# A change to a kernel

A Trainium2 kernel in raw Bass. Each change is traced through the code before it is run; then its result is given, and at the end why.

## The inputs

The reference program's inputs, by name, type and shape:

~~~text
x: float32 [4, 1024, 256]
ctx_1024: float32 [4, 64, 256]
mask_BxS2_bf0: bool [4, 64]
L0_attn_scaling: float32 [64]
L0_attn_qkv_w: float32 [1536, 256]
L0_attn_qkv_b: float32 [1536]
L0_attn_o_w: float32 [256, 1024]
L0_attn_o_b: float32 [256]
L0_xattn_Wq: float32 [256, 256]
L0_xattn_bq: float32 [256]
L0_xattn_Wkv: float32 [256, 512]
L0_xattn_bkv: float32 [512]
L0_xattn_Wout: float32 [256, 256]
L0_xattn_bout: float32 [256]
L0_ffn_signatures_raw: float32 [64, 256]
L0_ffn_knot_values: float32 [8]
L0_ffn_temperature: float32 [1]
L0_ffn_compress_w1: float32 [256, 64]
L0_ffn_compress_b1: float32 [64]
L0_ffn_compress_w2: float32 [64, 2]
L0_ffn_compress_b2: float32 [2]
L0_ffn_spline_w1: float32 [64, 2, 16]
L0_ffn_spline_b1: float32 [64, 16]
L0_ffn_spline_w2: float32 [64, 16, 1]
L0_ffn_spline_b2: float32 [64, 1]
L0_ffn_directions: float32 [64, 256]
L0_ffn_norm_gamma: float32 [256]
L0_ffn_norm_beta: float32 [256]
L0_ffn_output_scale: float32 [1]
~~~

## The kernel

This version passes the check below. Parts that the changes do not touch are left out, as marked.

~~~python
from contextlib import ExitStack
import concourse.bass as bass
from concourse import mybir
F32 = mybir.dt.float32
F32R = mybir.dt.float32r
U8 = mybir.dt.uint8
ALU = mybir.AluOpType
ACT = mybir.ActivationFunctionType
AX = mybir.AxisListType
P = 128
B, S, D = 4, 1024, 256
H, HD, KV = 16, 64, 4
CH = 512
NT = CH // P
CHUNKS = B * S // CH
PER_BATCH = S // CH
KC = D // P
KT = S // P
PAIRS = H // 2
UNITS = CHUNKS * PAIRS
SC = 64
XH = 16
XHD = D // XH
HB = P // XHD
CL, TPC = 8, 8
TILES = CL * TPC
GRID, COMP, KNOTS = 16, 64, 8
SMALL = 4 * GRID + 2
EPS = 1e-5
R_SOFTPLUS_0 = 1.442695041
EARLY, LATE = "early", "late"
PE, ACTE, DVE, POOL, SP = "tensor", "scalar", "vector", "gpsimd", "sync"
COLUMNS = [("q_bias", PAIRS), ("k_bias", KV // 2), ("bq2", KC), ("bk2", KC), ("scaling", 1), ("cb1", 1)]
ROWS = [("v_bias", KV * HD), ("o_bias", D), ("bout2", D), ("gamma", D), ("beta", D), ("cb2", 2), ("knots", KNOTS),
        ("temperature", 1), ("out_scale", 1)]
ROWS_N = sum(n for _, n in ROWS)
INPUTS = [
# ... lines 38 to 58 left out
class Queues:
    def __init__(self, nc, ctx):
        self.nc, self.ctx = nc, ctx
        self.semaphores, self.count = {}, {}
        self.queue = {e: [] for e in (PE, ACTE, DVE, POOL, SP)}
        self.waited = {e: {} for e in self.queue}
    def put(self, engine, stage, instruction, *tokens, dma=False):
        waits = []
        for token in tokens:
            if token is None:
                continue
            name, value = token
            if self.waited[engine].get(name, 0) < value:
                self.waited[engine][name] = value
                waits.append((name, value))
        token = None
        if stage is not None:
            if stage not in self.count:
                self.semaphores[stage] = self.ctx.enter_context(self.nc.semaphore(stage))
                self.count[stage] = 0
            self.count[stage] += 16 if dma else 1
            token = (stage, self.count[stage])
        self.queue[engine].append((waits, instruction, stage, 16 if dma else 1))
        return token
    def play(self, engine, eng):
        for waits, instruction, stage, by in self.queue[engine]:
            for name, value in waits:
                eng.wait_ge(self.semaphores[name], value)
            done = instruction(eng)
            if stage is not None:
                done.then_inc(self.semaphores[stage], by)
class Ring:
    def __init__(self, buffers):
        self.buffers, self.at = buffers, -1
        self.readers = [[] for _ in buffers]
    def take(self):
        self.at = (self.at + 1) % len(self.buffers)
        readers, self.readers[self.at] = self.readers[self.at], None
        assert readers is not None, "a buffer is taken before its readers are known"
        return self.at, self.buffers[self.at], readers
    def free(self, at, *tokens):
        self.readers[at] = list(tokens)
def build(nc, ins, out):
    with ExitStack() as ctx:
        q = Queues(nc, ctx)
        put = q.put
        pool_done = [None]
        def pool(stage, instruction, *tokens):
            pool_done[0] = put(POOL, stage, instruction, *tokens, pool_done[0])
            return pool_done[0]
        def sb(name, shape, dtype=F32):
            return ctx.enter_context(nc.sbuf_tensor(name, shape, dtype))
        def bank(name, banks=1):
            return ctx.enter_context(nc.psum_tensor(name, [P, banks * 512], F32))
# ... lines 113 to 122 left out
        def views(name, parts):
            tile, at, found = sb(name, [P, sum(n for _, n in parts)]), 0, []
            for _, n in parts:
                found.append(tile[:, at:at + n])
                at += n
            return tile, found
        columns, (q_bias, k_bias, bq2, bk2, scaling_column, cb1) = views("columns_sb", COLUMNS)
        rows_sb, (v_bias, o_bias, bout2, gamma, beta, cb2, knots, temperature, out_scale) = views("rows_sb", ROWS)
        minus_half = sb("minus_half", [P, NT])
        wq_hl = sb("wq_hl", [P, 2, KC, H * HD], F32R)
        wk_hl = sb("wk_hl", [P, 2, KC, KV * HD], F32R)
        wv_hl = sb("wv_hl", [P, 2, KC, KV * HD], F32R)
        wo = sb("wo", [P, PAIRS, D])
        x_in = sb("x_in", [P, NT, D])
        xT = Ring([sb(f"xT{i}", [P, 2, KC, CH], F32R) for i in range(3)])
        k_high = sb("k_high", [P, KV, S], F32R)
        k_low = sb("k_low", [P, KV, S], F32R)
        v_all = sb("v_all", [P, KT, KV * HD])
        q_hl = [sb(f"q_hl{i}", [P, 2, CH], F32R) for i in range(3)]
        q_max = [sb(f"q_max{i}", [P, 2, CH], F32R) for i in range(2)]
# ... lines 143 to 149 left out
        wout2 = sb("wout2", [P, KC, D])
        k2T = sb("k2T", [P, KC, B * SC])
        k2_block = sb("k2_block", [P, KC, HB, SC])
        v2_block = sb("v2_block", [P, B, XH // 2, 2, XHD])
        mask_add = sb("mask_add", [P, B * SC])
        route_w = sb("route_w", [P, KC, CL + TILES])
        cw1 = sb("cw1_sb", [P, KC, COMP])
        cw2 = sb("cw2_sb", [COMP, 2])
        table = sb("table", [TILES, SMALL + D])
        knot_step = sb("knot_step", [P, KNOTS - 1])
        inv_temp = sb("inv_temp", [P, 1])
        stats = sb("stats", [P, NT, 6])
        moments = sb("moments", [P, NT, 2])
        rstd = sb("rstd", [P, 2, NT])
        buf_a = sb("buf_a", [P, NT, D])
        buf_b = sb("buf_b", [P, NT, D])
        buf_c = sb("buf_c", [P, KC, CH])
        buf_d = sb("buf_d", [P, KC * CH])
        weights = Ring([sb(f"weights{i}", [P, CH]) for i in range(2)])
        row_stat = sb("row_stat", [P, 3, HB])
        p2T = sb("p2T", [P, 4, CH // 2])
        hT = p2T[0:COMP, 0:2, :].rearrange("p a b -> p (a b)")
        pickT = p2T[0:TILES, 2:4, :].rearrange("p a b -> p (a b)")
        route = sb("route", [P, NT, CL + TILES])
        comp = sb("comp", [P, 3, NT, 2])
        small = sb("small", [P, NT, SMALL])
        words = NT * CL * 8
        part = lambda n, size: buf_c[:, :, :].rearrange("p a b -> p (a b)")[:, n * words:n * words + size]
        gate = part(0, words).rearrange("p (k i c) -> p k i c", k=8, i=NT)
        intervals = part(1, words).rearrange("p (n k) -> p n k", k=KNOTS)
        picked_by = part(2, words).rearrange("p (i c t) -> p i c t", i=NT, c=CL)
        hidden = part(3, 2 * NT * GRID).rearrange("p (a i n) -> p a i n", a=2, i=NT)
        mag = sb("mag", [P, NT])
        def exp_set():
            put(ACTE, None, lambda e: e.preload_act_table_set("natural_log_exp_and_others"))
        exp_set()
        loads = {}
        def load(name, dst, src, *tokens):
            loads[name] = put(SP, f"load_{name}", lambda e: e.dma_start(dst, src), *tokens, dma=True)
            return loads[name]
        load("consts", consts[:, :], ins["consts"])
        def load_x(t, *tokens):
            rows = ins["x"][t * CH:(t + 1) * CH, :].rearrange("(i p) d -> p i d", p=P)
            return load("x_in", x_in[:, :, :], rows, *tokens)
        load_x(0)
        staged = heads_out[:, :, :].rearrange("p a b -> p (a b)")[:, 0:KC * (H + 2 * KV) * HD]
        staged = staged.rearrange("p (c n) -> p c n", c=KC)
        load("qkv_w", staged, ins["qkv_wT"].rearrange("(c p) n -> p c n", p=P))
        load("columns", columns[:, :], ins["columns"])
        load("setup_rows", buf_b[:, 2:4, :].rearrange("p a b -> p (a b)")[:, 0:D + HD], ins["setup_rows"].broadcast_to([P, D + HD]))
        bv2 = buf_b[:, 2, :]
        load("rows", rows_sb[:, :], ins["rows"].broadcast_to([P, ROWS_N]))
        ones_set = put(DVE, "setup_v", lambda e: e.memset(ones[:, :], 1.0))
        def fill(view, value):
            return pool("fills", lambda e: e.memset(view, value))
        half_set = fill(minus_half[:, :], -0.5)
        for i in range(2):
            fill(q_max[i][HD:P, :, :].bitcast(F32), 0.0)
            fill(minus_max[i][:, :, :], 0.0)
        fill(k_low[HD:P, :, :].bitcast(F32), 0.0)
        fill(k_low[HD:HD + 1, :, :].bitcast(F32), 1.0)
        filled = fill(v2_block[:, :, :, :, :], 0.0)
        def soft(k):
            return buf_c[:, :, :].rearrange("p a b -> p (a b)")[:, k * (HD + 1):(k + 1) * (HD + 1)]
        def vector(instruction, *tokens):
            return put(DVE, "softplus", instruction, *tokens)
        scaling, minus, least, e_, u_, log_u, u1 = [soft(k) for k in range(7)]
        g = vector(lambda e: e.tensor_copy(scaling[:, 0:HD], buf_b[:, 3, 0:HD]), loads["setup_rows"])
        g2 = vector(lambda e: e.tensor_copy(scaling[:, HD:HD + 1], scaling_column), loads["columns"])
        g = vector(lambda e: e.tensor_scalar(minus, scaling, -1.0, None, ALU.mult), g, g2)
        g = vector(lambda e: e.tensor_tensor(least, minus, scaling, ALU.min), g)
        g = put(ACTE, "softplus_exp", lambda e: e.activation(e_, least, ACT.Exp), g)
        g = vector(lambda e: e.tensor_scalar(u_, e_, 1.0, None, ALU.add), g)
        logged = put(ACTE, "softplus_ln", lambda e: e.activation(log_u, u_, ACT.Ln), g)
        rounded = vector(lambda e: e.tensor_scalar(u1, u_, -1.0, None, ALU.add), g)
        g = vector(lambda e: e.tensor_scalar(minus, u1, 1e-30, None, ALU.max), rounded)
        g = vector(lambda e: e.reciprocal(least, minus), g)
        g = vector(lambda e: e.tensor_tensor(minus, least, e_, ALU.mult), g)
        g = vector(lambda e: e.tensor_tensor(minus, minus, log_u, ALU.mult), g, logged)
        g = vector(lambda e: e.tensor_scalar(least, u1, 0.0, None, ALU.is_equal), g)
        g = vector(lambda e: e.tensor_tensor(least, least, e_, ALU.mult), g)
        g = vector(lambda e: e.tensor_tensor(minus, minus, least, ALU.add), g)
        g = vector(lambda e: e.scalar_tensor_tensor(
            out=least, in0=scaling, scalar=0.0, in1=minus, op0=ALU.max, op1=ALU.add), g)
        q_scale = minus
        scaled = vector(lambda e: e.tensor_scalar(q_scale, least, R_SOFTPLUS_0 / HD ** 0.5, None, ALU.mult), g)
        q_scaled = vector(lambda e: e.tensor_scalar(
            q_bias[:, :], q_bias[:, :], q_scale[:, HD:HD + 1], None, ALU.mult), scaled, loads["columns"])
        for c in range(KC):
            wq_scaled = staged[:, c, 0:H * HD].rearrange("p (h d) -> p h d", d=HD)
            q_weights = vector(lambda e, w=wq_scaled: e.tensor_tensor(
                w, w, q_scale[:, 0:HD].unsqueeze(1).broadcast_to([P, H, HD]), ALU.mult), scaled, loads["qkv_w"])
        split = {}
        for name, dst, at in (("q", wq_hl, 0), ("k", wk_hl, H * HD), ("v", wv_hl, (H + KV) * HD)):
            n = dst.shape[3]
            src = staged[:, :, at:at + n]
            high = put(DVE, "weights_high", lambda e, d=dst, s=src: e.tensor_copy(d[:, 0], s), loads["qkv_w"], q_weights)
            split[name] = put(DVE, "weights_low", lambda e, d=dst, s=src: e.tensor_tensor(
                d[:, 1], s, d[:, 0].bitcast(F32), ALU.subtract), high)
        norm_done = [None]
        def layer_norm(src, dst, *ready):
            tokens = []
            for i in range(NT):
                tokens.append(put(DVE, "bn_stats", lambda e, i=i: e.bn_stats(stats[:, i, :], src[:, i, :]),
                                  *ready, norm_done[0]))
            for i in range(NT):
                last = put(DVE, "bn_aggr", lambda e, i=i: e.bn_aggr(moments[:, i, :], stats[:, i, :]),
                           tokens[i], norm_done[0])
            add = pool("var_eps", lambda e: e.tensor_scalar(
                rstd[:, 0, :], moments[:, :, 1], EPS, None, ALU.add), last)
            root = pool("rstd", lambda e: e.tensor_tensor(
                rstd[:, 1, :], rstd[:, 0, :], minus_half[:, :], ALU.pow), add, half_set)
            yield LATE
            for i in range(NT):
                norm_done[0] = put(DVE, "normed", lambda e, i=i: e.tensor_scalar(
                    dst[:, i, :], src[:, i, :], moments[:, i, 0:1], rstd[:, 1, i:i + 1],
                    ALU.subtract, ALU.mult), root)
        def transposes(src, c, *ready):
            at, ps, free = misc.take()
            for i in range(NT):
                done = put(PE, "x_transposed" if i == NT - 1 else None, lambda e, i=i: e.transpose(
                    ps[:, i * P:(i + 1) * P], src[:, i, c * P:(c + 1) * P], ident), *ready, *free, loads["consts"])
            return at, ps, done
        x_ready, x_slot = {}, {}
        x_in_loaded = [loads["x_in"]]
        xT_readers = {}
        def prep(t):
            yield LATE
            yield from layer_norm(x_in, x_in, x_in_loaded[0])
            yield EARLY
            slot, buf, free = xT.take()
            x_slot[t] = (slot, buf)
            xT_readers[t] = []
            for c in range(KC):
                at, ps, done = transposes(x_in, c, norm_done[0])
                yield LATE
                high = put(ACTE, "xT_high", lambda e, ps=ps, c=c: e.activation(buf[:, 0, c, :], ps[:, :], ACT.Copy), done, *free)
                low = put(DVE, "xT_low", lambda e, ps=ps, c=c: e.tensor_tensor(
                    buf[:, 1, c, :], ps[:, :], buf[:, 0, c, :].bitcast(F32), ALU.subtract), done, high, *free)
                misc.free(at, low)
                if c < KC - 1:
                    yield EARLY
            x_ready[t] = low
            if t + 1 < CHUNKS:
                x_in_loaded[0] = load_x(t + 1, done)
        def three_products(ps_out, lhs, rhs, stage, *ready):
            terms = [(a, b, c) for c in range(KC) for a, b in ((0, 0), (0, 1), (1, 0))]
            for n, (a, b, c) in enumerate(terms):
                token = put(PE, stage if n == len(terms) - 1 else None, lambda e, a=a, b=b, c=c, n=n: e.matmul(
                    ps_out, lhs(a, c), rhs(b, c), start=n == 0, stop=n == len(terms) - 1), *ready)
            return token
        k_ready, v_ready = {}, {}
        k_read, v_read = {}, {}
        def project_k(b, half, c):
            t = b * PER_BATCH + c
            _, buf = x_slot[t]
            at, ps, free = misc.take()
            done = three_products(ps[:, :], lambda a, kc: wk_hl[:, a, kc, half * P:(half + 1) * P],
                                  lambda a, kc: buf[:, a, kc, :], "k_projected", *free, x_ready[t], split["k"])
            xT_readers[t].append(done)
            yield LATE
            cols = slice(c * CH, (c + 1) * CH)
            for head in range(2):
                g = 2 * half + head
                rows = slice(head * HD, (head + 1) * HD)
                for copy in range(2):
                    high = put(ACTE, "k_high", lambda e, g=g, r=rows, o=copy * HD: e.activation(
                        k_high[o:o + HD, g, cols], ps[r, :], ACT.Identity, bias=k_bias[r, half:half + 1]),
                        done, k_read.get(g), loads["columns"])
                low = put(DVE, "k_low", lambda e, g=g, r=rows: e.scalar_tensor_tensor(
                    out=k_low[0:HD, g, cols], in0=ps[r, :], scalar=k_bias[r, half:half + 1],
                    in1=k_high[r, g, cols].bitcast(F32), op0=ALU.add, op1=ALU.subtract), high)
                k_ready[b, g, c] = low
            misc.free(at, low)
        def project_v(b, half, c):
            t = b * PER_BATCH + c
            _, buf = x_slot[t]
            at, ps, free = misc.take()
            n = KV // 2 * HD
            for i in range(NT):
                done = three_products(
                    ps[:, i * n:(i + 1) * n], lambda a, kc, i=i: buf[:, a, kc, i * P:(i + 1) * P],
                    lambda a, kc: wv_hl[:, a, kc, half * n:(half + 1) * n], "v_projected", *free,
                    x_ready[t], split["v"])
            xT_readers[t].append(done)
            yield LATE
            token = put(DVE, "v_all", lambda e: e.tensor_tensor(
                v_all[:, c * NT:(c + 1) * NT, half * n:(half + 1) * n],
                ps[:, :].rearrange("p (i n) -> p i n", i=NT),
                v_bias[:, half * n:(half + 1) * n].unsqueeze(1).broadcast_to([P, NT, n]), ALU.add),
                done, loads["rows"], v_read.get(half))
            misc.free(at, token)
            v_ready[b, half, c] = token
        q_hl_ready, q_max_ready = {}, {}
        pass2_done, max_taken, shift_done = {}, {}, {}
# ... lines 345 to 350 left out
        def project_q(u):
            t, p = divmod(u, PAIRS)
            slot, buf = x_slot[t]
            dst = q_hl[u % 3]
            at, ps, free = misc.take()
            done = three_products(ps[:, :], lambda a, kc: wq_hl[:, a, kc, p * P:(p + 1) * P],
                                  lambda a, kc: buf[:, a, kc, :], "q_projected", *free, x_ready[t], split["q"])
            xT_readers[t].append(done)
            if p == PAIRS - 1:
# ... lines 360 to 362 left out
            for head in range(2):
                rows, other = slice(head * HD, (head + 1) * HD), slice((1 - head) * HD, (2 - head) * HD)
                high = put(ACTE, "q_high", lambda e, r=rows, h=head: e.activation(
                    dst[r, h, :], ps[r, :], ACT.Identity, bias=q_bias[r, p:p + 1]), done, q_scaled, old)
                low = put(DVE, "q_low", lambda e, r=rows, o=other, h=head: e.scalar_tensor_tensor(
                    out=dst[o, h, :], in0=ps[r, :], scalar=q_bias[r, p:p + 1], in1=dst[r, h, :].bitcast(F32),
# ... lines 369 to 476 left out
        def tail(t):
# ... lines 478 to 658 left out
            cal = [None]
            def calibrate(src, dst, *ready):
                flat = lambda k: gate[:, k].rearrange("p a b -> p (a b)")
                g = put(DVE, "gate", lambda e: e.tensor_scalar(
# ... lines 663 to 686 left out
            def picked(_):
                return picked_by[:, :, :, :].rearrange("p a b c -> p (a b) c")[:, :, 0:KNOTS - 1]
# ... lines 689 to 699 left out
            comp_ready = put(DVE, "tanh", lambda e: e.tensor_scalar(comp[:, 0], comp[:, 2], -2.0, 1.0, ALU.mult, ALU.add), z)
            def first_max(src, dst, ready):
                top = mag[:, :]
                g = put(DVE, "pick", lambda e: e.tensor_reduce(top, src, AX.X, ALU.max), ready)
                g = put(DVE, "pick", lambda e: e.tensor_tensor(
                    src, src, top.unsqueeze(2).broadcast_to([P, NT, CL]), ALU.is_equal), g)
                g = put(DVE, "pick", lambda e: e.tensor_tensor(
                    src, src, rank_row.unsqueeze(1).broadcast_to([P, NT, CL]), ALU.mult), g)
                g = put(DVE, "pick", lambda e: e.tensor_reduce(top, src, AX.X, ALU.max), g)
                return put(DVE, "pick", lambda e: e.tensor_tensor(
                    dst, src, top.unsqueeze(2).broadcast_to([P, NT, CL]), ALU.is_equal), g)
            yield from clusters
            cluster = first_max(gate[:, 3], gate[:, 4], cal[0])
            tiles = route[:, :, CL:].rearrange("p i (c t) -> p i c t", c=CL)
            g = put(DVE, "pick", lambda e: e.tensor_tensor(
                picked_by[:, :, :, :], tiles, gate[:, 4].unsqueeze(3).broadcast_to([P, NT, CL, TPC]), ALU.mult), cluster)
            g = put(DVE, "pick", lambda e: e.tensor_reduce(
                gate[:, 5], picked_by[:, :, :, :].rearrange("p i c t -> p i t c"), AX.X, ALU.add), g)
            yield LATE
            yield from calibrate(gate[:, 5], gate[:, 6], g)
            local = first_max(gate[:, 6], gate[:, 7], cal[0])
            g = put(DVE, "pick", lambda e: e.tensor_tensor(
                picked_by[:, :, :, :], gate[:, 4].unsqueeze(3).broadcast_to([P, NT, CL, TPC]),
                gate[:, 7].unsqueeze(2).broadcast_to([P, NT, CL, TPC]), ALU.mult), local)
            tail_free["route"] = g
            yield EARLY
            at, ps, free = misc.take()
            for i in range(NT):
                done = put(PE, "pickT" if i == NT - 1 else None, lambda e, i=i, ps=ps: e.transpose(
                    ps[0:TILES, i * P:(i + 1) * P], picked_by[:, i, :, :].rearrange("p c t -> p (c t)"), ident), *free, g)
            picks_read = done
            yield LATE
            pk = put(ACTE, "pickT_done", lambda e, ps=ps: e.activation(pickT, ps[0:TILES, :], ACT.Copy), done, tail_free["p2T"])
            misc.free(at, pk)
            yield EARLY
            directions = buf_d[:, :].rearrange("p (i d) -> p i d", i=NT)
            for i in range(NT):
# ... lines 737 to 742 left out
                yield LATE
                a1 = put(ACTE, "small", lambda e, i=i, ps=ps: e.activation(small[:, i, :], ps[:, 0:SMALL], ACT.Copy),
                         done, tail_free.get("small"))
                a2 = put(ACTE, "directions", lambda e, i=i, ps=ps: e.activation(
                    directions[:, i, :], ps[:, SMALL:SMALL + D], ACT.Copy), done, d_free)
                misc.free(at, a1, a2)
                yield EARLY if i < NT - 1 else LATE
            h0, h1 = hidden[:, 0], hidden[:, 1]
            by = lambda k: comp[:, 0, :, k:k + 1].broadcast_to([P, NT, GRID])
            g = put(DVE, "spline", lambda e: e.tensor_tensor(h0, small[:, :, 0:GRID], by(0), ALU.mult), a1, comp_ready)
            g2 = put(DVE, "spline", lambda e: e.tensor_tensor(h1, small[:, :, GRID:2 * GRID], by(1), ALU.mult), a1)
            g = put(DVE, "spline", lambda e: e.tensor_tensor(h0, h0, h1, ALU.add), g2)
            g = put(DVE, "spline", lambda e: e.tensor_tensor(h0, h0, small[:, :, 2 * GRID:3 * GRID], ALU.add), g)
            g = put(DVE, "spline", lambda e: e.scalar_tensor_tensor(
                out=h1, in0=h0, scalar=0.0, in1=small[:, :, 3 * GRID:4 * GRID], op0=ALU.max, op1=ALU.mult), g)
            g = put(DVE, "spline", lambda e: e.tensor_reduce(mag[:, :], h1, AX.X, ALU.add), g)
            g = put(DVE, "spline", lambda e: e.tensor_tensor(mag[:, :], mag[:, :], small[:, :, 4 * GRID], ALU.add), g)
            g = put(DVE, "spline", lambda e: e.tensor_scalar(mag[:, :], mag[:, :], out_scale[:, 0:1], None, ALU.mult),
                    g, loads["rows"])
            tail_free["small"] = tail_free["comp"] = g
            tail_free["c"] = [g, picks_read]
            for i in range(NT):
                y = put(DVE, "y", lambda e, i=i: e.scalar_tensor_tensor(
                    out=buf_b[:, i, :], in0=directions[:, i, :], scalar=mag[:, i:i + 1], in1=buf_b[:, i, :],
                    op0=ALU.mult, op1=ALU.add), g, a2)
            tail_free["d"] = y
            yield LATE
            yield from layer_norm(buf_b, buf_b, y)
            z = pool("gamma", lambda e: e.tensor_tensor(
                buf_b[:, :, :], buf_b[:, :, :], gamma[:, :].unsqueeze(1).broadcast_to([P, NT, D]), ALU.mult),
                norm_done[0], loads["rows"])
            z = pool("beta", lambda e: e.tensor_tensor(
                buf_b[:, :, :], buf_b[:, :, :], beta[:, :].unsqueeze(1).broadcast_to([P, NT, D]), ALU.add), z, loads["rows"])
            z = pool("x3", lambda e: e.tensor_tensor(buf_b[:, :, :], buf_b[:, :, :], buf_a[:, :, :], ALU.add), z)
            tail_free["a"] = z
            stored[t] = put(SP, "store", lambda e: e.dma_start(
                out[rows, :].rearrange("(i p) d -> p i d", p=P), buf_b[:, :, :]), z, dma=True)
        def run(generator):
            for _ in generator:
                pass
        run(prep(0))
        load("wo", wo[:, :, :], ins["o_wT"].rearrange("(j p) n -> p j n", p=P))
        run(prep(1))
        for half in range(2):
            for c in range(PER_BATCH):
                run(project_k(0, half, c))
                run(project_v(0, half, c))
        def setup_tail():
            nonlocal k2_ready, v2_ready, mask_ready, bq2_ready, route_w_ready, temp_ready
            load("wq2", wq2[:, :, :], ins["Wq"].rearrange("(c p) n -> p c n", p=P))
            load("wout2", wout2[:, :, :], ins["Wout"].rearrange("(c p) n -> p c n", p=P))
            wkv = buf_a[:, :, :].rearrange("p a b -> p (a b)").rearrange("p (c n) -> p c n", c=KC)
            load("wkv", wkv, ins["Wkv"].rearrange("(c p) n -> p c n", p=P))
            ctxT = buf_b[:, 0:2, :]
            load("ctxT", ctxT, ins["ctxT"].rearrange("(c p) n -> p c n", p=P))
            mask_words = buf_b[:, 3, HD:2 * HD].bitcast(mybir.dt.uint32)
            mask_u8 = buf_b[:, 3, HD:2 * HD].bitcast(U8)
            load("mask", mask_words, ins["mask"].broadcast_to([P, B * SC // 4]))
            load("sig", buf_c[:, :, 0:TILES], ins["sigT"].rearrange("(c p) n -> p c n", p=P))
            load("cw1", cw1[:, :, :], ins["cw1"].rearrange("(c p) n -> p c n", p=P))
            load("cw2", cw2[:, :], ins["cw2"])
            pad = fill(table[:, :], 0.0)
            parts = (("sw1", 0, 2 * GRID), ("sb1", 2 * GRID, GRID), ("sw2", 3 * GRID, GRID), ("sb2", 4 * GRID, 1),
                     ("directions", SMALL, D))
            for name, at, n in parts:
                table_ready.append(load(name, table[:, at:at + n], ins[name], pad))
            yield LATE
            yield LATE
            bq2_ready = put(DVE, "setup_v", lambda e: e.tensor_scalar(
                bq2[:, :], bq2[:, :], XHD ** -0.5, None, ALU.mult), loads["columns"])
            m = put(DVE, "setup_v", lambda e: e.tensor_copy(mask_add[:, :], mask_u8), loads["mask"])
            mask_ready = put(DVE, "setup_v", lambda e: e.tensor_scalar(
                mask_add[:, :], mask_add[:, :], -3e38, 3.0, ALU.mult, ALU.mult), m)
            yield EARLY
            for m_ in range(KC):
                at, ps, free = misc.take()
                for c in range(KC):
                    done = put(PE, "k2" if c else None, lambda e, m=m_, c=c, ps=ps: e.matmul(
                        ps[:, 0:B * SC], wkv[:, c, m * P:(m + 1) * P], ctxT[:, c, :], start=c == 0, stop=c == 1),
                        *free, loads["wkv"], loads["ctxT"])
                yield LATE
                k2_ready = put(ACTE, "k2T", lambda e, m=m_, ps=ps: e.activation(
                    k2T[:, m, :], ps[:, 0:B * SC], ACT.Identity, bias=bk2[:, m:m + 1]), done, loads["columns"])
                misc.free(at, k2_ready)
                yield EARLY
            for b in range(B):
                at, ps, free = misc.take()
                for hh in range(2):
                    for c in range(KC):
                        done = put(PE, "v2" if c else None, lambda e, b=b, c=c, hh=hh, ps=ps: e.matmul(
                            ps[hh * SC:(hh + 1) * SC, 0:D], ctxT[:, c, b * SC:(b + 1) * SC],
                            wkv[:, c, D:2 * D], start=c == 0, stop=c == 1), *free)
                tail_free["a"] = done
                yield LATE
                for hh in range(2):
                    r = slice(hh * SC, (hh + 1) * SC)
                    v2_ready = put(DVE, "v2_block", lambda e, b=b, hh=hh, r=r, ps=ps: e.tensor_tensor(
                        v2_block[r, b, :, hh, :], ps[r, 0:D].rearrange("p (j a n) -> p j a n", a=2, n=XHD)[:, :, hh, :],
                        bv2[r, :].rearrange("p (j a n) -> p j a n", a=2, n=XHD)[:, :, hh, :], ALU.add),
                        done, loads["setup_rows"], filled)
                misc.free(at, v2_ready)
                yield EARLY if b < B - 1 else LATE
            raw = buf_c[:, :, 0:TILES]
            tern, diff = buf_c[:, :, TILES:2 * TILES], buf_c[:, :, 2 * TILES:3 * TILES]
            g = put(DVE, "sigs", lambda e: e.tensor_scalar(diff, raw, -0.3, None, ALU.is_lt), loads["sig"])
            g2 = put(DVE, "sigs", lambda e: e.tensor_scalar(tern, raw, 0.3, None, ALU.is_gt), loads["sig"])
            g = put(DVE, "sigs", lambda e: e.tensor_tensor(tern, tern, diff, ALU.subtract), g2)
            g = put(DVE, "sigs", lambda e: e.tensor_tensor(diff, tern, raw, ALU.subtract), g)
            sig = route_w[:, :, CL:]
            g = put(DVE, "sigs", lambda e: e.tensor_tensor(sig, raw, diff, ALU.add), g)
            by_tile = sig.rearrange("p k (c t) -> p k t c", c=CL)
            total, negative = buf_c[:, :, 192:192 + CL], buf_c[:, :, 208:208 + CL]
            g = put(DVE, "sigs", lambda e: e.tensor_tensor(total, by_tile[:, :, 0, :], by_tile[:, :, 1, :], ALU.add), g)
            for i in range(2, TPC):
                g = put(DVE, "sigs", lambda e, i=i: e.tensor_tensor(total, total, by_tile[:, :, i, :], ALU.add), g)
            yield LATE
            g = put(DVE, "sigs", lambda e: e.tensor_scalar(negative, total, 0.0, None, ALU.is_lt), g)
            g = put(DVE, "sigs", lambda e: e.tensor_scalar(total, total, 0.0, None, ALU.is_gt), g)
            route_w_ready = put(DVE, "sigs", lambda e: e.tensor_tensor(
                route_w[:, :, 0:CL], total, negative, ALU.subtract), g)
            tail_free["c"] = [route_w_ready]
            g = put(DVE, "setup_v", lambda e: e.tensor_scalar(inv_temp[:, :], temperature, 1e-6, None, ALU.add), loads["rows"])
            g = put(DVE, "setup_v", lambda e: e.reciprocal(mag[:, 0:1], inv_temp[:, :]), g)
            g = put(DVE, "setup_v", lambda e: e.tensor_scalar(inv_temp[:, :], mag[:, 0:1], -1.0, None, ALU.mult), g)
            temp_ready = put(DVE, "setup_v", lambda e: e.tensor_tensor(
                knot_step[:, :], knots[:, 1:KNOTS], knots[:, 0:KNOTS - 1], ALU.subtract), g, loads["rows"])
        k2_ready = v2_ready = mask_ready = bq2_ready = route_w_ready = temp_ready = None
        table_ready = []
        Q_AHEAD, MAX_AHEAD, SHIFT_AHEAD, PV_BEHIND, FINISH_BEHIND = 14, 11, 4, 2, 4
        background = [setup_tail()]
        extra = {}
        def at_step(step, piece):
            extra.setdefault(step, []).append(piece)
        period = PAIRS * KT
        for b in range(B):
            start = b * PER_BATCH * period
            if b + 1 < B:
                at_step(start + 2 * KT, ("prep", 2 * b + 2))
                at_step(start + 6 * KT, ("prep", 2 * b + 3))
                last = start + (PER_BATCH - 1) * period
                for half in range(2):
                    for c in range(PER_BATCH):
                        at_step(last + (4 * half + 4) * KT + 1 + 2 * c, ("k", b + 1, half, c))
                        at_step(last + (4 * half + 5) * KT + 2 + 2 * c, ("v", b + 1, half, c))
        for t in range(CHUNKS):
            at_step((t + 1) * period + FINISH_BEHIND + 1, ("tail", t))
        units, preps = [], []
        wanted = {}
        def go_on(generators, at, phase):
            if at >= len(generators) or wanted.get(generators[at], EARLY) != phase:
                return False
            wanted[generators[at]] = next(generators[at], None)
            return True
        for step in range(-Q_AHEAD, UNITS * KT + FINISH_BEHIND + 2):
            def unit_at(offset):
                u, r = divmod(step + offset, KT)
                return (u, r) if 0 <= u < UNITS else (None, r)
            u, r = unit_at(Q_AHEAD)
            if u is not None and r == 0:
                units.append(project_q(u))
            u, r = unit_at(SHIFT_AHEAD)
            if u is not None and r == 0:
                units.append(shift_rows(u))
            u, r = unit_at(-(KT - 1) - FINISH_BEHIND)
            if u is not None and r == 0:
                units.append(finish(u))
            for what, *rest in extra.get(step, []):
                if what == "tail":
                    background.append(tail(*rest))
                else:
                    preps.append({"k": project_k, "v": project_v, "prep": prep}[what](*rest))
            u, i = unit_at(MAX_AHEAD)
            if u is not None:
                take_max(u, i)
            for at in range(len(units)):
# ... lines 918 to 920 left out
            u, kt = unit_at(-PV_BEHIND)
            if u is not None:
                attend(u, kt)
            for at in range(len(units)):
# ... lines 925 to 927 left out
            u, kt = unit_at(0)
            if u is not None:
                score_keys(u, kt)
            for generators in (units, preps, background):
                generators[:] = [g for g in generators if wanted.get(g, EARLY) is not None]
        for generators in (preps, background):
            for generator in generators:
                run(generator)
        last_store = stored[CHUNKS - 1]
        block = ctx.enter_context(nc.Block())
        @block.tensor
        def _(eng):
            q.play(PE, eng)
        @block.scalar
        def _(eng):
            q.play(ACTE, eng)
        @block.vector
        def _(eng):
            q.play(DVE, eng)
        @block.gpsimd
        def _(eng):
            q.play(POOL, eng)
        @block.sync
        def _(eng):
            q.play(SP, eng)
            eng.wait_ge(q.semaphores[last_store[0]], last_store[1])
def kernel(**inputs):
# ... lines 955 to 964 left out
    arrays = {
# ... lines 966 to 968 left out
        "columns": np.concatenate([
            qkv_b[0:H * HD].reshape(PAIRS, P).T, qkv_b[H * HD:(H + KV) * HD].reshape(KV // 2, P).T,
            a["L0_xattn_bq"].reshape(KC, P).T, a["L0_xattn_bkv"][0:D].reshape(KC, P).T,
            np.tile(a["L0_attn_scaling"], 2).reshape(P, 1), np.tile(a["L0_ffn_compress_b1"], 2).reshape(P, 1)], axis=1),
# ... lines 973 to 993 left out
    in_map, ins = {}, {}
    for name, shape in INPUTS:
# ... lines 996 to 998 left out
        ins[name] = nc.dram_tensor(f"in_{name}", shape, mybir.dt.from_np(array.dtype), kind="ExternalInput").ap()
    out = nc.dram_tensor("out_x", (B * S, D), F32, kind="ExternalOutput").ap()
# ... lines 1001 to 1004 left out
~~~

## The check

Each version is built for the chip and then run in the instruction-level simulator with its race detector on. The run must end, and the outputs must be finite and agree with the reference within bounds. A version can fail by a data race, a semaphore race, a deadlock, NaN or inf, wrong values, a read of memory that it has not written, or a refusal by the build. The simulator fills memory that was never written with NaN and refuses most reads of bytes that still belong to an earlier tile.

## Change 1, to the kernel above

~~~diff
--- before.py
+++ after.py
@@ -188,10 +188,10 @@
             loads[name] = put(SP, f"load_{name}", lambda e: e.dma_start(dst, src), *tokens, dma=True)
             return loads[name]
         load("consts", consts[:, :], ins["consts"])
-        def load_x(t, *tokens):
+        def load_x(t, dst, *tokens):
             rows = ins["x"][t * CH:(t + 1) * CH, :].rearrange("(i p) d -> p i d", p=P)
-            return load("x_in", x_in[:, :, :], rows, *tokens)
-        load_x(0)
+            return load("x_first" if dst is buf_a else "x_in", dst[:, :, :], rows, *tokens)
+        x_loaded = {0: (x_in, load_x(0, x_in)), 1: (buf_a, load_x(1, buf_a))}
         staged = heads_out[:, :, :].rearrange("p a b -> p (a b)")[:, 0:KC * (H + 2 * KV) * HD]
         staged = staged.rearrange("p (c n) -> p c n", c=KC)
         load("qkv_w", staged, ins["qkv_wT"].rearrange("(c p) n -> p c n", p=P))
@@ -209,43 +209,45 @@
         fill(k_low[HD:P, :, :].bitcast(F32), 0.0)
         fill(k_low[HD:HD + 1, :, :].bitcast(F32), 1.0)
         filled = fill(v2_block[:, :, :, :, :], 0.0)
-        def soft(k):
-            return buf_c[:, :, :].rearrange("p a b -> p (a b)")[:, k * (HD + 1):(k + 1) * (HD + 1)]
-        def vector(instruction, *tokens):
-            return put(DVE, "softplus", instruction, *tokens)
-        scaling, minus, least, e_, u_, log_u, u1 = [soft(k) for k in range(7)]
-        g = vector(lambda e: e.tensor_copy(scaling[:, 0:HD], buf_b[:, 3, 0:HD]), loads["setup_rows"])
-        g2 = vector(lambda e: e.tensor_copy(scaling[:, HD:HD + 1], scaling_column), loads["columns"])
-        g = vector(lambda e: e.tensor_scalar(minus, scaling, -1.0, None, ALU.mult), g, g2)
-        g = vector(lambda e: e.tensor_tensor(least, minus, scaling, ALU.min), g)
-        g = put(ACTE, "softplus_exp", lambda e: e.activation(e_, least, ACT.Exp), g)
-        g = vector(lambda e: e.tensor_scalar(u_, e_, 1.0, None, ALU.add), g)
-        logged = put(ACTE, "softplus_ln", lambda e: e.activation(log_u, u_, ACT.Ln), g)
-        rounded = vector(lambda e: e.tensor_scalar(u1, u_, -1.0, None, ALU.add), g)
-        g = vector(lambda e: e.tensor_scalar(minus, u1, 1e-30, None, ALU.max), rounded)
-        g = vector(lambda e: e.reciprocal(least, minus), g)
-        g = vector(lambda e: e.tensor_tensor(minus, least, e_, ALU.mult), g)
-        g = vector(lambda e: e.tensor_tensor(minus, minus, log_u, ALU.mult), g, logged)
-        g = vector(lambda e: e.tensor_scalar(least, u1, 0.0, None, ALU.is_equal), g)
-        g = vector(lambda e: e.tensor_tensor(least, least, e_, ALU.mult), g)
-        g = vector(lambda e: e.tensor_tensor(minus, minus, least, ALU.add), g)
-        g = vector(lambda e: e.scalar_tensor_tensor(
-            out=least, in0=scaling, scalar=0.0, in1=minus, op0=ALU.max, op1=ALU.add), g)
-        q_scale = minus
-        scaled = vector(lambda e: e.tensor_scalar(q_scale, least, R_SOFTPLUS_0 / HD ** 0.5, None, ALU.mult), g)
-        q_scaled = vector(lambda e: e.tensor_scalar(
-            q_bias[:, :], q_bias[:, :], q_scale[:, HD:HD + 1], None, ALU.mult), scaled, loads["columns"])
-        for c in range(KC):
-            wq_scaled = staged[:, c, 0:H * HD].rearrange("p (h d) -> p h d", d=HD)
-            q_weights = vector(lambda e, w=wq_scaled: e.tensor_tensor(
-                w, w, q_scale[:, 0:HD].unsqueeze(1).broadcast_to([P, H, HD]), ALU.mult), scaled, loads["qkv_w"])
-        split = {}
-        for name, dst, at in (("q", wq_hl, 0), ("k", wk_hl, H * HD), ("v", wv_hl, (H + KV) * HD)):
-            n = dst.shape[3]
-            src = staged[:, :, at:at + n]
-            high = put(DVE, "weights_high", lambda e, d=dst, s=src: e.tensor_copy(d[:, 0], s), loads["qkv_w"], q_weights)
-            split[name] = put(DVE, "weights_low", lambda e, d=dst, s=src: e.tensor_tensor(
-                d[:, 1], s, d[:, 0].bitcast(F32), ALU.subtract), high)
+        q_scaled, split = None, {}
+        def softplus_and_weights():
+            nonlocal q_scaled
+            def soft(k):
+                return buf_c[:, :, :].rearrange("p a b -> p (a b)")[:, k * (HD + 1):(k + 1) * (HD + 1)]
+            def vector(instruction, *tokens):
+                return put(DVE, "softplus", instruction, *tokens)
+            scaling, minus, least, e_, u_, log_u, u1 = [soft(k) for k in range(7)]
+            g = vector(lambda e: e.tensor_copy(scaling[:, 0:HD], buf_b[:, 3, 0:HD]), loads["setup_rows"])
+            g2 = vector(lambda e: e.tensor_copy(scaling[:, HD:HD + 1], scaling_column), loads["columns"])
+            g = vector(lambda e: e.tensor_scalar(minus, scaling, -1.0, None, ALU.mult), g, g2)
+            g = vector(lambda e: e.tensor_tensor(least, minus, scaling, ALU.min), g)
+            g = put(ACTE, "softplus_exp", lambda e: e.activation(e_, least, ACT.Exp), g)
+            g = vector(lambda e: e.tensor_scalar(u_, e_, 1.0, None, ALU.add), g)
+            logged = put(ACTE, "softplus_ln", lambda e: e.activation(log_u, u_, ACT.Ln), g)
+            rounded = vector(lambda e: e.tensor_scalar(u1, u_, -1.0, None, ALU.add), g)
+            g = vector(lambda e: e.tensor_scalar(minus, u1, 1e-30, None, ALU.max), rounded)
+            g = vector(lambda e: e.reciprocal(least, minus), g)
+            g = vector(lambda e: e.tensor_tensor(minus, least, e_, ALU.mult), g)
+            g = vector(lambda e: e.tensor_tensor(minus, minus, log_u, ALU.mult), g, logged)
+            g = vector(lambda e: e.tensor_scalar(least, u1, 0.0, None, ALU.is_equal), g)
+            g = vector(lambda e: e.tensor_tensor(least, least, e_, ALU.mult), g)
+            g = vector(lambda e: e.tensor_tensor(minus, minus, least, ALU.add), g)
+            g = vector(lambda e: e.scalar_tensor_tensor(
+                out=least, in0=scaling, scalar=0.0, in1=minus, op0=ALU.max, op1=ALU.add), g)
+            q_scale = minus
+            scaled = vector(lambda e: e.tensor_scalar(q_scale, least, R_SOFTPLUS_0 / HD ** 0.5, None, ALU.mult), g)
+            q_scaled = vector(lambda e: e.tensor_scalar(
+                q_bias[:, :], q_bias[:, :], q_scale[:, HD:HD + 1], None, ALU.mult), scaled, loads["columns"])
+            for c in range(KC):
+                wq_scaled = staged[:, c, 0:H * HD].rearrange("p (h d) -> p h d", d=HD)
+                q_weights = vector(lambda e, w=wq_scaled: e.tensor_tensor(
+                    w, w, q_scale[:, 0:HD].unsqueeze(1).broadcast_to([P, H, HD]), ALU.mult), scaled, loads["qkv_w"])
+            for name, dst, at in (("q", wq_hl, 0), ("k", wk_hl, H * HD), ("v", wv_hl, (H + KV) * HD)):
+                n = dst.shape[3]
+                src = staged[:, :, at:at + n]
+                high = put(DVE, "weights_high", lambda e, d=dst, s=src: e.tensor_copy(d[:, 0], s), loads["qkv_w"], q_weights)
+                split[name] = put(DVE, "weights_low", lambda e, d=dst, s=src: e.tensor_tensor(
+                    d[:, 1], s, d[:, 0].bitcast(F32), ALU.subtract), high)
         norm_done = [None]
         def layer_norm(src, dst, *ready):
             tokens = []
@@ -271,11 +273,12 @@
                     ps[:, i * P:(i + 1) * P], src[:, i, c * P:(c + 1) * P], ident), *ready, *free, loads["consts"])
             return at, ps, done
         x_ready, x_slot = {}, {}
-        x_in_loaded = [loads["x_in"]]
+        x_read = {}
         xT_readers = {}
         def prep(t):
-            yield LATE
-            yield from layer_norm(x_in, x_in, x_in_loaded[0])
+            x_in, loaded = x_loaded[t]
+            yield LATE
+            yield from layer_norm(x_in, x_in, loaded)
             yield EARLY
             slot, buf, free = xT.take()
             x_slot[t] = (slot, buf)
@@ -290,8 +293,10 @@
                 if c < KC - 1:
                     yield EARLY
             x_ready[t] = low
-            if t + 1 < CHUNKS:
-                x_in_loaded[0] = load_x(t + 1, done)
+            x_read[t] = done
+            follower = t + 1 if t else 2
+            if t != 1 and follower < CHUNKS:
+                x_loaded[follower] = x_in, load_x(follower, x_in, done)
         def three_products(ps_out, lhs, rhs, stage, *ready):
             terms = [(a, b, c) for c in range(KC) for a, b in ((0, 0), (0, 1), (1, 0))]
             for n, (a, b, c) in enumerate(terms):
@@ -780,19 +785,18 @@
         def run(generator):
             for _ in generator:
                 pass
+        load("wo", wo[:, :, :], ins["o_wT"].rearrange("(j p) n -> p j n", p=P))
         run(prep(0))
-        load("wo", wo[:, :, :], ins["o_wT"].rearrange("(j p) n -> p j n", p=P))
         run(prep(1))
-        for half in range(2):
-            for c in range(PER_BATCH):
-                run(project_k(0, half, c))
-                run(project_v(0, half, c))
+        softplus_and_weights()
+        for c in range(PER_BATCH):
+            run(project_k(0, 0, c))
         def setup_tail():
             nonlocal k2_ready, v2_ready, mask_ready, bq2_ready, route_w_ready, temp_ready
             load("wq2", wq2[:, :, :], ins["Wq"].rearrange("(c p) n -> p c n", p=P))
             load("wout2", wout2[:, :, :], ins["Wout"].rearrange("(c p) n -> p c n", p=P))
             wkv = buf_a[:, :, :].rearrange("p a b -> p (a b)").rearrange("p (c n) -> p c n", c=KC)
-            load("wkv", wkv, ins["Wkv"].rearrange("(c p) n -> p c n", p=P))
+            load("wkv", wkv, ins["Wkv"].rearrange("(c p) n -> p c n", p=P), x_read[1])
             ctxT = buf_b[:, 0:2, :]
             load("ctxT", ctxT, ins["ctxT"].rearrange("(c p) n -> p c n", p=P))
             mask_words = buf_b[:, 3, HD:2 * HD].bitcast(mybir.dt.uint32)
@@ -874,6 +878,9 @@
         def at_step(step, piece):
             extra.setdefault(step, []).append(piece)
         period = PAIRS * KT
+        for what, half in (("v", 0), ("k", 1), ("v", 1)):
+            for c in range(PER_BATCH):
+                at_step(-Q_AHEAD, (what, 0, half, c))
         for b in range(B):
             start = b * PER_BATCH * period
             if b + 1 < B:
~~~

### Trace

1. The hunks in order:
 - `load_x` gains `dst`. Chunk 0 loads into `x_in` (semaphore `load_x_in`), chunk 1 into `buf_a` (`load_x_first`).
 - The softplus chain and weight split become `softplus_and_weights()`. It touches `buf_c`, `buf_b[:, 3, 0:HD]`, `scaling_column`, `q_bias`, `staged` and the `wq_hl`/`wk_hl`/`wv_hl` tiles.
 - `x_in_loaded` goes; `x_read` comes.
 - `prep` takes its source from `x_loaded[t]`.
 - The end of `prep` picks `follower`.
 - The `wo` load moves ahead of `prep(0)`. The softplus moves behind `prep(1)`. Only k half 0 is projected up front.
 - The `wkv` load waits on `x_read[1]`.
 - v half 0, k half 1 and v half 1 of batch 0 go to step -14.

2. Chunk sources by hand. t=0: source `x_in`, follower 2, `x_loaded[2] = x_in`. t=1: source `buf_a`, follower 2, but `t != 1` is false, so no load. t=2: follower 3 into `x_in`. t=6 gives 7; t=7 gives 8, which is not below CHUNKS=8. Every chunk has one load. `load_x_in` reaches 16 for chunk 0, 32 for chunk 2, and so on to 112 for chunk 7. Each reload waits for `done`, a PE token behind the norm that waited on the previous count, so two DMAs never share the semaphore in flight. `load_x_first` stops at 16.

3. Does a reload of `x_in` overwrite bytes still read? `done` is the last transpose of c=1. The Trainium skill says matmuls complete in program order, so c=0 has been read too. The DVE reads precede `norm_done`, on which the transposes wait. Closed.

4. `buf_a` now holds chunk 1 until the transposes of `prep(1)` read it. The next writer printed is `load("wkv", wkv, ..., x_read[1])`. `x_read[1]` exists because `run(prep(1))` completes before `setup_tail` is advanced. The first access to `buf_a` is the load itself, so nothing unwritten is read.

5. Names. `q_scaled` is None at first and assigned by `nonlocal` during `softplus_and_weights()`. `project_q` is first advanced in the step loop, after that call, and sees the real token. `split["k"]` exists before `project_k(0, 0, 0)`, because the call stands above that loop. The first read under each name comes after its writer.

6. SP queue order after the change: consts, x0, x1, qkv_w, columns, setup_rows, rows, wo, x2 (waits on PE `done` of `prep(0)`), then from `setup_tail`: wq2, wout2, wkv (waits on `x_read[1]`), ctxT, mask, sig, cw1, and so on. Can SP block something it feeds? `prep(0)` needs x0 and consts; softplus needs setup_rows, columns and qkv_w. All stand before x2. `prep(1)` needs x1, also before. No cycle appears.

7. What ordering left with the moved block? The softplus used to stand first on DVE, ahead of every `normed`. The old `load_x(1, done)` on SP waited on PE transposes, which waited on `norm_done[0]`, a DVE token behind the whole softplus. Every later SP load was therefore behind the softplus. The new DVE order is ones, the norm and `xT_low` of chunk 0, the same of chunk 1, then the softplus and splits.

8. Which later loads write the softplus bytes? Its scratch is `buf_c` flat words k*65 to k*65+64, k from 0 to 6: `scaling` 0-64, `minus` 65-129, and on to word 454. `setup_tail` issues `load("sig", buf_c[:, :, 0:TILES], ...)` with no token. With TILES=64 and CH=512, that writes words 0-63 and 512-575 of each partition. Words 0-63 lie in `scaling`.

9. Is there a wait that puts sig behind the softplus? SP's waits before sig are `done` of `prep(0)` and `x_read[1]`. The latter is the PE token of the c=1 transposes of chunk 1. Those wait on the chunk 1 `norm_done[0]`, the consts and `*free` of the misc slot, whose readers are at most `xT_low` tokens of earlier preparation. On DVE all of these precede the first softplus instruction. Nothing from stage `softplus`, `weights_low`, `q_projected` or `k_projected` is awaited by SP before sig. The `pad` token comes after sig and belongs to the table loads.

10. Is an order the other way present? `scaling` is written by `tensor_copy` waiting on `loads["setup_rows"]` and, for the last column, `loads["columns"]`. No softplus instruction waits on `loads["sig"]`; the first wait on it is in "sigs", much later. `scaling` is then read by the multiply by -1, by the min, and last by `scalar_tensor_tensor(out=least, in0=scaling, ...)` near the end. Between them run an Exp and a Ln on ScalarE and about ten DVE operations. The sig DMA may issue once the c=1 transposes are done, just as DVE starts the last `xT_low` and then the softplus. The two accesses are unordered and also close in time. The reverse also fails: if sig lands first, `tensor_copy` destroys the signatures that "sigs" reads as `raw`.

11. The other `setup_tail` loads. ctxT goes to `buf_b[:, 0:2]`, mask to `buf_b[:, 3, 64:128]`; the softplus reads `buf_b[:, 3, 0:64]`. These are disjoint. `bv2` in `buf_b[:, 2]` is untouched.

12. `staged` lies in `heads_out`. The output of unit 0 needs v half 0, which waits on `split["v"]`, the last split. The write of that output into `heads_out` is in left-out lines of finish, so no more can be said.

13. Deferred projections: six generators enter `preps` at step -14; score and attend of unit 0 start at steps 0 and 2. The stepping lines are left out, so the pace cannot be fixed. The xT slot of chunk 0 is retaken by `prep(3)` from step 48, well after these readers are appended.

14. Weighing. Source rotation, the `buf_a` reuse and the names hold. The fault is sig against `scaling` on `buf_c` words 0-63: the wait that had ordered them came only through the softplus preceding the norms on DVE, and that is gone. The race detector should meet it during setup, before any output can be compared; wrong values would be its consequence. The forecast is a data race.

Verdict before the run: it fails with a data race (chance of passing: 4 in 100).

### Result

The version failed with a data race.

~~~text
RaceCondition: Single-core race (core 0)
WRITE(buf_c) without proper synchronization with prior op WRITE(buf_c) which is DVE instruction #30, but this WRITE is only synchronized with DVE instructions through #27. The current op is SDMA packets on HWDGE queue of SP (qSPDynamicHW) engines 0,1,2,3,4,5,6,7,8,9,10,11,12,13,14,15 (#14 on engine 0).
Prior Instruction I-14408 : DVE TensorCopy wait:S[load_setup_rows]>=16 out=[dt.float32@buf_c_set:[[1024, 128], [1, 64]]] in=[dt.float32@buf_b_set+768:[[1024, 128], [1, 64]]]  update:S[softplus]++1
Current Instruction I-22379 :  SP DMACopy out=[dt.float32@buf_c_set:[[1024, 128], [512, 2], [1, 64]]] in=[dt.float32@in_sigT_set:[[64, 128], [8192, 2], [1, 64]]] queue=qSPDynamicHW mode=Copy oob_is_err=True cce_op=AluOpType.bypass single_packet=False ant_dge_precooked=True  update:S[load_sig]+=16
~~~

## Trying a fix

Steps 8 to 10 found it. The prior write, DVE #30, is the `tensor_copy` into `scaling`; the current write is the `load_sig` DMA, synchronized only through DVE #27. The sig load must wait on `split["v"]`, behind every scratch access.

~~~diff
--- before.py
+++ after.py
@@ -803,5 +803,5 @@
             mask_u8 = buf_b[:, 3, HD:2 * HD].bitcast(U8)
             load("mask", mask_words, ins["mask"].broadcast_to([P, B * SC // 4]))
-            load("sig", buf_c[:, :, 0:TILES], ins["sigT"].rearrange("(c p) n -> p c n", p=P))
+            load("sig", buf_c[:, :, 0:TILES], ins["sigT"].rearrange("(c p) n -> p c n", p=P), split["v"])
             load("cw1", cw1[:, :, :], ins["cw1"].rearrange("(c p) n -> p c n", p=P))
             load("cw2", cw2[:, :], ins["cw2"])
~~~

The third `weights_low` increment follows the chained softplus and both `q_weights` multiplies, so the DMA comes behind all scratch uses. The chain needs consts, x0, x1, setup_rows, columns and qkv_w, all issued before sig, so SP closes no cycle. The semaphore ends at 3. The later sigs writes to `buf_c` inherit the order through `load_sig`. Remaining risk: another race hidden by this one, likely in left-out consumers of the deferred projections or of `heads_out`; the printed tokens make that small. Chance of passing: 88 in 100.

The patched version passed the check.

The run confirms that the sig load was the only race the check met, in the simulator only, since the patched version was not run on a chip. The wait cures it but adds more order than needed: the weight splits never touch `buf_c`, yet sig and SP's later loads wait for them. By the printed code `q_scaled` on the same load would suffice, since the last read of `scaling` comes before it. The change's other parts stay.

## Why change 1 failed

Two writes to the same words need an order between them. The Trainium skill ("DMA: Bandwidth & Descriptors") says that the DMA engines do not wait on semaphores and that any wait happens on the issuing sequencer before dispatch. To come behind the softplus, the sig load therefore needs a wait of its own or one ahead of it on SP. Before the change that was the wait of `load_x(1, done)`, behind norms that followed the softplus on DVE. A chip would be exposed too: either order of landing could spoil `scaling` or the signatures.

The trace in hindsight. The forecast before the first run was right, and steps 8 to 10 decided it.

One small slip: step 7 says "The softplus used to stand first on DVE", but the memset of `ones` (`ones_set`) stood before it; the ordering argument is unaffected.

The counts in steps 2, 8 and 13 recount correctly: 112 for `load_x_in`, word 454, step 48.

Step 12 and the pace in step 13 rest on left-out lines. The patched version keeps the `buf_a` reuse, the source rotation and the deferred projections and passes, which settles those doubts for the simulator's check.

To carry over. When a block that uses scratch memory is moved later on its engine, list the DMAs and the other engines' instructions that touch that scratch, and check for each whether its order came only through a wait on an instruction that used to follow the block.
